# A change to a kernel

A Trainium2 kernel in Tile for eight cores. Each change is traced through the code before it is run; then its result is given, and at the end why.

## The inputs

From the reference program:

~~~python
kernel_name = 'mk_macaron_d1_jaxref_r8_fc11b5'
_drawn_inputs = setup_float32
def setup_float32(seed: int=0):
    np.random.seed(seed)
    _w = jnp.asarray
    def _L0_attn_setup():
        import math
        import jax, jax.numpy as jnp
        import numpy as np
        EMBED_DIM = 128
        NUM_HEADS = 16
        HEAD_DIM = EMBED_DIM // NUM_HEADS
        def _xavier(key, fan_in, fan_out):
            lim = math.sqrt(6.0 / (fan_in + fan_out))
            return jax.random.uniform(key, (fan_out, fan_in), jnp.float32, -lim, lim)
        key = jax.random.key(0)
        kx, kq, kk, kv, ko = jax.random.split(key, 5)
        B, L = (4, 256)
        x = jax.random.normal(kx, (B, L, EMBED_DIM), jnp.float32)
        return {'x': x, 'wq': _xavier(kq, EMBED_DIM, EMBED_DIM), 'bq': jnp.zeros((EMBED_DIM,), jnp.float32), 'wk': _xavier(kk, EMBED_DIM, EMBED_DIM), 'bk': jnp.zeros((EMBED_DIM,), jnp.float32), 'wv': _xavier(kv, EMBED_DIM, EMBED_DIM), 'bv': jnp.zeros((EMBED_DIM,), jnp.float32), 'wo': _xavier(ko, EMBED_DIM, EMBED_DIM), 'bo': jnp.zeros((EMBED_DIM,), jnp.float32)}
    _L0_attn_in = _L0_attn_setup()
    def _L0_ffn_setup():
        import jax, jax.numpy as jnp
        import numpy as np
        EMB = 128
        FF = 4 * EMB
        def _ternary(w):
            scale = jnp.maximum(jnp.mean(jnp.abs(w)), 1e-08)
            w_t = jnp.clip(jnp.round(w / scale), -1.0, 1.0)
            return w + jax.lax.stop_gradient(w_t - w)
        key = jax.random.key(0)
        kx, k1, k2, kb1, kb2 = jax.random.split(key, 5)
        x = jax.random.normal(kx, (4, 256, EMB), dtype=jnp.float32)
        lim1 = 1.0 / np.sqrt(EMB)
        lim2 = 1.0 / np.sqrt(FF)
        W1 = jax.random.uniform(k1, (FF, EMB), jnp.float32, -lim1, lim1)
        b1 = jax.random.uniform(kb1, (FF,), jnp.float32, -lim1, lim1)
        W2 = jax.random.uniform(k2, (EMB, FF), jnp.float32, -lim2, lim2)
        b2 = jax.random.uniform(kb2, (EMB,), jnp.float32, -lim2, lim2)
        return {'x': x, 'W1': W1, 'b1': b1, 'W2': W2, 'b2': b2}
    _L0_ffn_in = _L0_ffn_setup()
    _d = {'L0_attn_x': _L0_attn_in['x'], 'L0_attn_wq': _L0_attn_in['wq'], 'L0_attn_bq': _L0_attn_in['bq'], 'L0_attn_wk': _L0_attn_in['wk'], 'L0_attn_bk': _L0_attn_in['bk'], 'L0_attn_wv': _L0_attn_in['wv'], 'L0_attn_bv': _L0_attn_in['bv'], 'L0_attn_wo': _L0_attn_in['wo'], 'L0_attn_bo': _L0_attn_in['bo'], 'L0_ffn_W1': _L0_ffn_in['W1'], 'L0_ffn_b1': _L0_ffn_in['b1'], 'L0_ffn_W2': _L0_ffn_in['W2'], 'L0_ffn_b2': _L0_ffn_in['b2']}
    _x0 = _d['L0_attn_x']
    _d['L0_attn_x'] = jax.random.normal(jax.random.fold_in(jax.random.key(0), 1), (16, 512, 128), dtype=_x0.dtype)
    del _x0
    return _d
def setup_float32(seed=0):
    import zlib
    import numpy as np
    out = dict(_drawn_inputs(seed))
    spreads = {'L0_attn_bq': (0.0, 0.8),
     'L0_attn_bk': (0.0, 2.0),
     'L0_attn_bv': (0.0, 0.8),
     'L0_attn_bo': (0.0, 2.0)}
    factors = {'L0_attn_wq': 8.0,
     'L0_attn_wk': 8.0,
     'L0_attn_wv': 8.0,
     'L0_attn_wo': 8.0,
     'L0_ffn_b1': 8.0,
     'L0_ffn_b2': 64.0}
    for name, (base, spread) in spreads.items():
        noise = np.random.default_rng([zlib.crc32(name.encode()), seed]).standard_normal(out[name].shape)
        drawn = base * np.exp(spread * noise) if base else spread * noise
        out[name] = jnp.asarray(drawn.astype(out[name].dtype))
    for name, factor in factors.items():
        out[name] = (out[name] * factor).astype(out[name].dtype)
    return out
def setup_inputs():
    return {k: jnp.asarray(v).astype(jnp.bfloat16) for k, v in setup_float32(0).items()}
~~~

## The kernel

This version passes the check below.

~~~python
import concourse.bass as bass
import concourse.tile as tile
from concourse import mybir
from concourse.masks import make_identity
F32 = mybir.dt.float32
F16 = mybir.dt.float16
U32 = mybir.dt.uint32
I32 = mybir.dt.int32
U16 = mybir.dt.uint16
BF16 = mybir.dt.bfloat16
ALU = mybir.AluOpType
ACT = mybir.ActivationFunctionType
AX = mybir.AxisListType
MS = 64.0
SHIFT = 70.0
ZMAX = 1e33
def input_shard_spec():
    return {"L0_attn_x": (("core_a", "core_b", "hbm"), None, None)}
def kernel(tc, ins, outs):
    nc = tc.nc
    x, out = ins["L0_attn_x"], outs[0]
    NB = x.shape[0]
    E = mybir.EngineType
    with (
        tc.tile_pool(name="const", bufs=1) as cp,
        tc.tile_pool(name="work", bufs=2) as wp,
        tc.tile_pool(name="pp", bufs=7) as pp,
        tc.tile_pool(name="psS", bufs=2, space=bass.MemoryType.PSUM) as psS,
        tc.tile_pool(name="psM", bufs=3, space=bass.MemoryType.PSUM) as psM,
        tc.manual_schedule(engines={E.PE, E.Activation, E.DVE, E.Pool}),
    ):
        xin = [cp.tile([128, 4, 128], BF16, name=f"xin{b}") for b in range(NB)]
        xv = [x[b].rearrange("(p c) d -> p c d", c=4) for b in range(NB)]
        w1 = cp.tile([128, 4, 128], BF16, name="w1")
        w2 = cp.tile([128, 512], BF16, name="w2")
        wl = {n: cp.tile([128, 128], BF16, name=n) for n in ("wq", "wk", "wv", "wo")}
        b1b = cp.tile([128, 4], BF16, name="b1b")
        b2b = cp.tile([128, 128], BF16, name="b2b")
        bob = cp.tile([128, 128], BF16, name="bob")
        brow = cp.tile([1, 1, 128], BF16, name="brow")
        bvc = cp.tile([128, 1], BF16, name="bvc")
        nc.scalar.dma_start(out=w1[:], in_=ins["L0_ffn_W1"].rearrange("(p c) d -> p c d", c=4))
        nc.sync.dma_start(out=xin[0][:], in_=xv[0])
        nc.sync.dma_start(out=w2[:], in_=ins["L0_ffn_W2"][:, :])
        nc.scalar.preload_act_table_set("gelu_and_others")
        nc.scalar.dma_start(out=xin[1][:], in_=xv[1])
        nc.sync.dma_start(out=b1b[:], in_=ins["L0_ffn_b1"].rearrange("(p c) -> p c", c=4))
        nc.sync.dma_start(out=b2b[:], in_=ins["L0_ffn_b2"][:].partition_broadcast(128))
        for n in ("wk", "wq", "wv", "wo"):
            nc.sync.dma_start(out=wl[n][:], in_=ins["L0_attn_" + n][:, :])
        nc.sync.dma_start(out=brow[:, 0, :], in_=ins["L0_attn_bq"].rearrange("(o e) -> o e", o=1))
        nc.sync.dma_start(out=bvc[:], in_=ins["L0_attn_bv"].rearrange("(e o) -> e o", o=1))
        nc.sync.dma_start(out=bob[:], in_=ins["L0_attn_bo"][:].partition_broadcast(128))
        wz = cp.tile([128, 512], BF16, name="wz")
        nc.vector.memset(wz[:].bitcast(U32), 0)
        def warm(n, pool=psM):
            pw = pool.tile([128, 512], F32, tag="A" if pool is psM else "S", name="pw")
            for _ in range(n):
                nc.tensor.matmul(out=pw[:], lhsT=wz[:, 0:128], rhs=wz[:], start=True, stop=True)
        idb = cp.tile([128, 128], BF16, name="idb")
        make_identity(nc, idb[:])
        nhalf = cp.tile([128, 4], F32, name="nhalf")
        nc.gpsimd.memset(nhalf[:], -0.5)
        wqk = cp.tile([128, 2, 2, 8, 16], BF16, name="wqk")
        nc.vector.memset(wqk[:].rearrange("p a g j i -> p (a g j i)").bitcast(U32), 0)
        nmax = []
        for i in range(2):
            t = cp.tile([128, 2, 16, 16], BF16, name=f"nmax{i}")
            nc.vector.memset(t[:].rearrange("p a h i -> p (a h i)").bitcast(U32), 0)
            nmax.append(t)
        onesf = cp.tile([128, 128], F32, name="onesf")
        nc.vector.memset(onesf[:], 1.0 / 65536.0)
        c256 = cp.tile([128, 128], BF16, name="c256")
        nc.vector.memset(c256[:], 1.0 / 256.0)
        c128 = cp.tile([128, 128], BF16, name="c128")
        nc.vector.memset(c128[:], 1.0 / 128.0)
        browp = cp.tile([1, 3, 16, 16], F16, name="browp")
        nc.vector.memset(browp[:].rearrange("p a h i -> p (a h i)").bitcast(U32), 0)
        idh = cp.tile([128, 128], F16, name="idh")
        nc.gpsimd.tensor_copy(out=idh[:], in_=idb[:])
        vx = cp.tile([128, NB * 16, 4, 9], F16, name="vx")
        nc.gpsimd.memset(vx[:, :, :, 8:9], 1.0)
        kt = []
        for b in range(NB):
            t = cp.tile([128, 4, 16, 16], F16, name=f"kt{b}")
            nc.gpsimd.memset(t[:].rearrange("p c h i -> p (c h i)").bitcast(U32), 0)
            kt.append(t)
        negm = cp.tile([128, 1], F16, name="negm")
        nc.gpsimd.memset(negm[:], -1.0 / 512.0)
        def stats(st, xs, c):
            nc.vector.bn_stats(out=st[:, c, :], in_=xs[:, c, :])
        def rstd(mv, st, rs, c0, n):
            for c in range(c0, c0 + n):
                nc.vector.bn_aggr(out=mv[:, c, :], in_=st[:, c, :])
            nc.vector.tensor_scalar(out=rs[:, c0 : c0 + n], in0=mv[:, c0 : c0 + n, 1], scalar1=1e-5, scalar2=None, op0=ALU.add)
            nc.gpsimd.tensor_tensor(out=rs[:, c0 : c0 + n], in0=rs[:, c0 : c0 + n], in1=nhalf[:, :n], op=ALU.pow)
        def ln_tiles(n, tag):
            return [wp.tile([128, n, k] if k else [128, n], F32, tag=f"{tag}{nm}", name=nm) for nm, k in (("st", 6), ("mv", 2), ("rs", 0))]
        def ln_stats(xs, n, tag):
            st, mv, rs = ln_tiles(n, tag)
            for c0 in range(0, n, 2):
                stats(st, xs, c0)
                stats(st, xs, c0 + 1)
                rstd(mv, st, rs, c0, 2)
            return mv, rs
        def normalize(xs, n, tag, mv, rs, eng):
            xn = wp.tile([128, n, 128], F16, tag=tag + "xn", name="xn")
            for c in range(n):
                eng.tensor_scalar(out=xn[:, c, :], in0=xs[:, c, :], scalar1=mv[:, c, 0:1], scalar2=rs[:, c : c + 1],
                                  op0=ALU.subtract, op1=ALU.mult)
            return xn
        def turn(xn, n):
            ptt = psM.tile([128, n, 128], F16, tag="A", name="ptt")
            for c in range(n):
                nc.tensor.transpose(ptt[:, c, :], xn[:, c, :], idh[:])
            return ptt
        def ln_apply(xs, n, tag, mv, rs, xT=None):
            ptt = turn(normalize(xs, n, tag, mv, rs, nc.vector), n)
            if xT is None:
                xT = cp.tile([128, n, 128], F16, name=tag + "xT")
            nc.vector.tensor_copy(out=xT[:], in_=ptt[:])
            return xT
        def begin_hidden(n):
            return [begin_pair(n, c0) for c0 in (0, 2)]
        def begin_pair(n, c0):
            pair = psS.tile([128, 2, 512 if n > 2 else n * 128], F32, tag="S", name="ph")
            ph = pair[:, :, : n * 128]
            w = 1 if n > 2 else 2
            for c in range(0, 2, w):
                nc.tensor.matmul(out=ph[:, c : c + w, :], lhsT=b1T[:], rhs=idb[0:4, c0 + c : c0 + c + w].unsqueeze(2).to_broadcast([4, w, n * 128]),
                                 start=True, stop=False)
            return ph
        def hidden(xT, n, tag, phs=None):
            hs = wp.tile([128, 4, n, 128], F16, tag=tag + "h", name="hs")
            for c0 in (0, 2):
                yield hidden_pair(xT, n, hs, c0, phs[c0 // 2] if phs else begin_pair(n, c0))
        def hidden_pair(xT, n, hs, c0, ph=None):
            biased = ph is not None
            if not biased:
                pair = psS.tile([128, 2, 512 if n > 2 else n * 128], F32, tag="S", name="ph")
                ph = pair[:, :, : n * 128]
            for c in range(2):
                nc.tensor.matmul(out=ph[:, c, :], lhsT=w1T[:, c0 + c, :], rhs=xT.rearrange("p n t -> p (n t)"), start=not biased, stop=(not biased or c == 1 or n > 2))
            if biased:
                nc.scalar.activation(out=hs[:, c0 : c0 + 2].rearrange("p c n t -> p c (n t)"), in_=ph, func=ACT.Gelu)
            else:
                for c in range(2):
                    nc.scalar.activation(out=hs[:, c0 + c].rearrange("p n t -> p (n t)"), in_=ph[:, c, :], func=ACT.Gelu, bias=b1f[:, c0 + c : c0 + c + 1])
            return hs
        def hidden_b(xT, n, tag):
            hs = wp.tile([128, 4, n, 128], F16, tag=tag + "h", name="hs")
            for c0 in (0, 2):
                yield hidden_pair(xT, n, hs, c0)
        def all_of(gen):
            r = None
            for r in gen:
                pass
            return r
        def project_out(hs, n, py, resid):
            nc.tensor.matmul(out=py[:], lhsT=c256[:], rhs=b2b[:].unsqueeze(1).to_broadcast([128, n, 128]), start=True, stop=False)
            if resid is not None:
                nc.tensor.matmul(out=py[:], lhsT=idb[:], rhs=resid, start=False, stop=False)
            yield
            for c in range(4):
                for t in range(n):
                    nc.tensor.matmul(out=py[:, t, :], lhsT=hs[:, c, t, :], rhs=w2T[:, c, :], start=False, stop=(c == 3 and t == n - 1))
                yield
        wsum = cp.tile([128, 2], F32, name="wsum")
        thr = cp.tile([128, 2], F32, name="thr")
        nthr = cp.tile([128, 2], F32, name="nthr")
        def tern_sum(w, i, name):
            junk = cp.tile([128, 512], BF16, name=name + "j")
            nc.scalar.activation(out=junk[:], in_=w, func=ACT.Abs, accum_out=wsum[:, i : i + 1])
            pm = psM.tile([128, 512], F32, tag="A", name="pm")
            nc.tensor.matmul(out=pm[:, 0:1], lhsT=onesf[:], rhs=wsum[:, i : i + 1], start=True, stop=True)
            return pm
        def tern_cut(w, i, val, name, pm, between=None):
            nc.vector.tensor_scalar(out=thr[:, i : i + 1], in0=pm[:, 0:1], scalar1=1e-8, scalar2=0.5, op0=ALU.max, op1=ALU.mult)
            nc.vector.tensor_scalar(out=nthr[:, i : i + 1], in0=thr[:, i : i + 1], scalar1=-1.0, scalar2=None, op0=ALU.mult)
            pos = cp.tile([128, 512], BF16, name=name + "p")
            nc.vector.tensor_scalar(out=pos[:], in0=w, scalar1=thr[:, i : i + 1], scalar2=val, op0=ALU.is_gt, op1=ALU.mult)
            if between is not None:
                between()
            neg = cp.tile([128, 512], BF16, name=name + "n")
            nc.vector.tensor_scalar(out=neg[:], in0=w, scalar1=nthr[:, i : i + 1], scalar2=val, op0=ALU.is_lt, op1=ALU.mult)
            t = cp.tile([128, 512], BF16, name=name + "t")
            nc.vector.tensor_tensor(out=t[:], in0=pos[:], in1=neg[:], op=ALU.subtract)
            return t
        w1f = w1[:].rearrange("p c d -> p (c d)")
        warm(7)
        mv0, rs0 = ln_stats(xin[0], 4, "l10")
        pm1 = tern_sum(w1f, 0, "t1")
        warm(2)
        pm2 = tern_sum(w2[:], 1, "t2")
        warm(3)
        b1f = cp.tile([128, 4], F32, name="b1f")
        nc.gpsimd.tensor_copy(out=b1f[:], in_=b1b[:])
        xn0 = wp.tile([128, 4, 128], F16, tag="l10xn", name="xn")
        nmr = cp.tile([128, 4], F32, name="nmr")
        def apply0(c0):
            nc.vector.scalar_tensor_tensor(out=nmr[:, c0 : c0 + 2], in0=mv0[:, c0 : c0 + 2, 0], scalar=-1.0, in1=rs0[:, c0 : c0 + 2], op0=ALU.mult, op1=ALU.mult)
            for c in range(c0, c0 + 2):
                nc.scalar.activation(out=xn0[:, c, :], in_=xin[0][:, c, :], func=ACT.Identity, scale=rs0[:, c : c + 1], bias=nmr[:, c : c + 1])
        st1, mv1, rs1 = ln_tiles(4, "l11")
        stats(st1, xin[1], 0)
        stats(st1, xin[1], 1)
        apply0(0)
        stats(st1, xin[1], 2)
        stats(st1, xin[1], 3)
        t1 = tern_cut(w1f, 0, 1.0, "t1", pm1, lambda: apply0(2))
        w1T = cp.tile([128, 4, 128], F16, name="w1T")
        pt = psM.tile([128, 4, 128], BF16, tag="A", name="pt1")
        for c in range(4):
            nc.tensor.transpose(pt[:, c, :], t1[:, c * 128 : (c + 1) * 128], idb[:])
        nc.scalar.copy(out=w1T[:], in_=pt[:])
        ptt = turn(xn0, 4)
        xT1 = [cp.tile([128, 4, 128], F16, name=f"l1{b}xT") for b in range(NB)]
        nc.vector.tensor_copy(out=xT1[0][:], in_=ptt[:])
        rstd(mv1, st1, rs1, 0, 4)
        ids = cp.tile([128, 128], BF16, name="ids")
        nc.gpsimd.tensor_scalar(out=ids[:], in0=idb[:], scalar1=1.0 / MS, scalar2=0.0, op0=ALU.mult, op1=ALU.add)
        one1 = cp.tile([1, 1], F16, name="one1")
        nc.gpsimd.memset(one1[:], 1.0)
        nc.gpsimd.memset(browp[:, 1, :, 8:9], MS)
        nc.gpsimd.memset(browp[:, 2, :, 8:9], -SHIFT / MS)
        nc.gpsimd.tensor_scalar(out=browp[:, 0, :, 0:8], in0=brow[:, 0, :].rearrange("p (h i) -> p h i", h=16),
                                scalar1=0.25, scalar2=0.0, op0=ALU.mult, op1=ALU.add)
        bvb = cp.tile([128, 128], BF16, name="bvb")
        nc.gpsimd.tensor_copy(out=bvb[:], in_=bvc[:].to_broadcast([128, 128]))
        hs0 = all_of(hidden_b(xT1[0][:], 4, "f"))
        t2 = tern_cut(w2[:], 1, 0.5, "t2", pm2)
        p3 = psM.tile([128, 4, 128], BF16, tag="A", name="pt3")
        for i, n in enumerate(("wq", "wk", "wv", "wo")):
            nc.tensor.transpose(p3[:, i, :], wl[n][:], idb[:])
        py0 = psM.tile([128, 4, 128], F32, tag="po", bufs=1, name="py0")
        out0 = project_out(hs0, 4, py0, xin[0][:])
        next(out0)
        w2T = cp.tile([128, 4, 128], F16, name="w2T")
        pt = psM.tile([128, 4, 128], BF16, tag="A", name="pt2")
        t2v = t2[:].rearrange("d (p c) -> d c p", c=4)
        for c in range(4):
            nc.tensor.transpose(pt[:, c, :], t2v[:, c, :], idb[:])
        xn1 = wp.tile([128, 4, 128], F16, tag="l11xn", name="xn")
        def apply1(c0):
            for c in range(c0, c0 + 2):
                nc.vector.tensor_scalar(out=xn1[:, c, :], in0=xin[1][:, c, :], scalar1=mv1[:, c, 0:1], scalar2=rs1[:, c : c + 1], op0=ALU.subtract, op1=ALU.mult)
        apply1(0)
        nc.vector.tensor_copy(out=w2T[:], in_=pt[:])
        apply1(2)
        next(out0)
        next(out0)
        ptt = turn(xn1, 4)
        nc.vector.tensor_copy(out=xT1[1][:], in_=ptt[:])
        next(out0)
        next(out0)
        hs1 = all_of(hidden_b(xT1[1][:], 4, "f"))
        pb = psM.tile([128, 512], F32, tag="A", name="pb")
        for i in range(3):
            for g in range(2):
                nc.tensor.matmul(out=pb[:, i * 2 + g : i * 2 + g + 1], lhsT=browp[:, i, g * 8 : g * 8 + 8, :].rearrange("p j i -> p (j i)"),
                                 rhs=one1[:], start=True, stop=True)
        ptb = psM.tile([4, 128], BF16, tag="A", name="ptb")
        nc.tensor.transpose(ptb[:], b1b[:], idb[:])
        b1T = cp.tile([4, 128], BF16, name="b1T")
        mv, rs = ln_stats(py0, 4, "l20")
        for i in range(2):
            nc.vector.tensor_scalar(
                out=wqk[:, i, :, :, 0:8],
                in0=p3[:, i, :].rearrange("p (g j i) -> p g j i", g=2, j=8),
                scalar1=0.25 if i == 0 else 1.0, scalar2=None, op0=ALU.mult,
            )
        wkvo = cp.tile([128, 3, 128], BF16, name="wkvo")
        nc.vector.tensor_copy(out=wkvo[:], in_=p3[:, 1:4, :])
        bqk = cp.tile([128, 6], F32, name="bqk")
        nc.vector.tensor_copy(out=bqk[:], in_=pb[:, 0:6])
        mask = cp.tile([128, 8], F32, name="mask")
        nc.vector.tensor_reduce(out=mask[:], in_=idb[:].rearrange("p (j i) -> p j i", j=8), axis=AX.X, op=ALU.add)
        nc.vector.tensor_copy(out=b1T[:], in_=ptb[:])
        nc.scalar.preload_act_table_set("exp_and_others")
        xn = normalize(py0, 4, "l20", mv, rs, nc.vector)
        x1 = [cp.tile([128, 4, 128], F32, name=f"x1_{b}") for b in range(NB)]
        nc.scalar.copy(out=x1[0][:], in_=py0[:])
        py1 = psM.tile([128, 4, 128], F32, tag="A", name="py1")
        all_of(project_out(hs1, 4, py1, xin[1][:]))
        nc.scalar.copy(out=x1[1][:], in_=py1[:])
        kT = [cp.tile([128, 2, 512], F16, name=f"k{b}") for b in range(NB)]
        kBD = cp.tile([128, NB * 16, 512], F16, name="kBD")
        kS = cp.tile([128, NB * 16, 64], F16, name="kS")
        qA = cp.tile([128, NB * 2, 512], F16, name="qA")
        xTs = [cp.tile([128, 4, 128], F16, name=f"xT2{b}") for b in range(NB)]
        xTc = [cp.tile([128, 4, 128], F16, name=f"xTc{b}") for b in range(NB)]
        def center(b, xn, nxh=None):
            pm = psM.tile([128, 512], F32, tag="A", name="pmean")
            for c in range(4):
                nc.tensor.matmul(out=pm[:, 0:1], lhsT=xn[:, c, :], rhs=negm[:], start=(c == 0), stop=(c == 3))
            if nxh is not None:
                nc.vector.tensor_copy(out=nxh[:], in_=pm[:, 0:1])
            nxb = wp.tile([128, 1], F32, tag="nxb", name="nxb")
            nc.vector.tensor_copy(out=nxb[:], in_=pm[:, 0:1])
            return nxb
        def project(b, i, g, on_act):
            dst = (qA[:, 2 * b + g, :], kT[b][:, g, :])[i]
            src = (xTs, xTc)[i][b]
            pq = psM.tile([128, 512], F32, tag="A", name="pq")
            nc.tensor.matmul(out=pq[:], lhsT=wqk[:, i, g].rearrange("p j i -> p (j i)"),
                             rhs=src[:].rearrange("p n t -> p (n t)"), start=True, stop=True)
            bias = bqk[:, i * 2 + g : i * 2 + g + 1]
            if on_act:
                nc.scalar.activation(out=dst, in_=pq[:], func=ACT.Identity, bias=bias)
            else:
                nc.vector.tensor_scalar(out=dst, in0=pq[:], scalar1=bias, scalar2=None, op0=ALU.add)
        def spread(b, h, eng):
            eng.tensor_scalar(out=kBD[:, 16 * b + h, :], in0=kT[b][:, h // 8, :], scalar1=mask[:, h % 8 : h % 8 + 1], scalar2=0.0, op0=ALU.mult, op1=ALU.add)
        def begin_rows(nxh):
            pk = psM.tile([128, 4, 128], F32, tag="A", name="pk")
            nc.tensor.matmul(out=pk[:], lhsT=nxh[:].to_broadcast([128, 128]), rhs=wkvo[:, 0, :].unsqueeze(1).to_broadcast([128, 4, 128]),
                             start=True, stop=False)
            return pk
        def key_rows(b, pk=None):
            src = xTs[b] if pk is not None else xTc[b]
            first = pk is None
            if first:
                pk = psM.tile([128, 4, 128], F32, tag="A", name="pk")
            for c in range(4):
                nc.tensor.matmul(out=pk[:, c, :], lhsT=src[:, c, :], rhs=wkvo[:, 0, :], start=first, stop=first or c == 3)
            return pk[:].rearrange("p c (h i) -> p c h i", h=16)
        def key_squares(b, sq, src, gs, on_act):
            hs_ = slice(8 * gs[0], 8 * gs[-1] + 8)
            if on_act:
                nc.scalar.activation(out=sq[:, :, hs_, :], in_=src[:, :, hs_, :], func=ACT.Square)
                nc.scalar.copy(out=kt[b][:, :, hs_, 0:8], in_=src[:, :, hs_, :])
            else:
                nc.vector.tensor_copy(out=kt[b][:, :, hs_, 0:8], in_=src[:, :, hs_, :])
                nc.gpsimd.tensor_tensor(out=sq[:, :, hs_, :], in0=kt[b][:, :, hs_, 0:8], in1=kt[b][:, :, hs_, 0:8], op=ALU.mult)
        def select(b, sq, gs):
            nh = 8 * len(gs)
            k = kt[b][:, :, 8 * gs[0] : 8 * gs[0] + nh, :]
            n = wp.tile([128, 4, nh], F32, tag=f"n{nh}", name="n")
            nc.vector.tensor_reduce(out=n[:], in_=sq[:, :, 8 * gs[0] : 8 * gs[0] + nh, :], axis=AX.X, op=ALU.add)
            yield
            m = wp.tile([128, 2, nh], U16, tag=f"m{nh}", name="m")
            nc.vector.tensor_tensor(out=m[:], in0=n[:, 2:4], in1=n[:, 0:2], op=ALU.is_gt)
            n2 = wp.tile([128, 2, nh], F32, tag=f"n2{nh}", name="n2")
            nc.vector.tensor_tensor(out=n2[:], in0=n[:, 2:4], in1=n[:, 0:2], op=ALU.max)
            nc.vector.copy_predicated(out=k[:, 0:2, :, 0:8], mask=m[:].unsqueeze(3).to_broadcast([128, 2, nh, 8]), data=k[:, 2:4, :, 0:8])
            yield
            m2 = wp.tile([128, nh], U16, tag=f"m2{nh}", name="m2")
            nc.vector.tensor_tensor(out=m2[:], in0=n2[:, 1], in1=n2[:, 0], op=ALU.is_gt)
            nc.vector.copy_predicated(out=k[:, 0, :, 0:8], mask=m2[:].unsqueeze(2).to_broadcast([128, nh, 8]), data=k[:, 1, :, 0:8])
            yield
            ptt = psM.tile([128, len(gs), 128], F16, tag="A", name="pks")
            for i in range(len(gs)):
                nc.tensor.transpose(ptt[:, i, :], k[:, 0, 8 * i : 8 * i + 8, :].rearrange("p j i -> p (j i)"), idh[:])
            nc.vector.tensor_copy(out=ks[b][:, gs[0] : gs[0] + len(gs), :], in_=ptt[:].rearrange("p g (k o) -> p g k o", o=2)[:, :, :, 0])
            yield
        ks = [cp.tile([128, 2, 64], F16, name=f"ks{b}") for b in range(NB)]
        ready = set()
        def spread_s(b, h, eng):
            ready.add((b, h))
            eng.tensor_scalar(out=kS[:, 16 * b + h, :], in0=ks[b][:, h // 8, :], scalar1=mask[:, h % 8 : h % 8 + 1], scalar2=0.0, op0=ALU.mult, op1=ALU.add)
        def values(b, on_act):
            pv = psM.tile([128, 4, 128], F32, tag="A", name="pv")
            for c in range(4):
                nc.tensor.matmul(out=pv[:, c, :], lhsT=xTs[b][:, c, :], rhs=wkvo[:, 1, :], start=True, stop=True)
            for c in range(4):
                src = pv[:, c].rearrange("p (h i) -> p h i", h=16)
                dst = vx[:, 16 * b : 16 * b + 16, c, 0:8]
                if on_act:
                    nc.scalar.copy(out=dst, in_=src)
                else:
                    nc.vector.tensor_copy(out=dst, in_=src)
        units = [(0, 0, 2), (0, 2, 2), (1, 0, 2), (1, 2, 1), (1, 3, 1)]
        LAST = units[-1]
        items = [(u, tuple(range(h, h + 2 // u[2]))) for u in units for h in range(0, 16, 2 // u[2])]
        qBt, pos_, Ps = {}, {}, {}
        x2 = {u: cp.tile([128, u[2], 128], F32, name=f"x2{i}") for i, u in enumerate(units)}
        xT3t = [cp.tile([128, 4, 128], F16, name=f"xT3{b}") for b in range(NB)]
        xT3 = {(b, c0, n): xT3t[b][:, c0 : c0 + n, :] for b, c0, n in units}
        zmax = cp.tile([128, len(units)], F32, name="zmax")
        def search(u, h, w):
            b, c0, n = u
            nm = nmax[units.index(u) % 2]
            for qc in range(n):
                c = c0 + qc
                pa = psM.tile([128, w, 64], F32, tag="A", name="pa")
                nc.tensor.matmul(out=pa[:], lhsT=qA[:, 2 * b + h // 8, c * 128 : c * 128 + 128], rhs=kS[:, 16 * b + h : 16 * b + h + w, :], start=True, stop=True)
                nc.vector.tensor_reduce(out=nm[:, qc, h : h + w, 8], in_=pa[:], axis=AX.X, op=ALU.max, negate=True)
        def shifted(u, g, heads):
            b, c0, n = u
            nm = nmax[units.index(u) % 2]
            pq = psM.tile([128, n * 128], F32, tag="A", name="pqB")
            for qc in range(n):
                nc.tensor.matmul(out=pq[:, qc * 128 : qc * 128 + 128], lhsT=nm[:, qc, 8 * g : 8 * g + 8, :].rearrange("p j i -> p (j i)"),
                                 rhs=ids[:], start=True, stop=True)
            t = wp.tile([128, n * 128], F16, tag="qB", bufs=4, name="qB")
            nc.vector.scalar_tensor_tensor(out=t[:], in0=pq[:], scalar=bqk[:, 4 + g : 5 + g], in1=qA[:, 2 * b + g, c0 * 128 : (c0 + n) * 128],
                                           op0=ALU.add, op1=ALU.add)
            for h in heads:
                qBt[u, h] = t
        def scores(u, hs_):
            b, c0, n = u
            s = psS.tile([128, len(hs_), 4, n * 128], F32, tag="S", name="s")
            for i, h in enumerate(hs_):
                for kc in range(4):
                    nc.tensor.matmul(out=s[:, i, kc, :], lhsT=kBD[:, 16 * b + h, kc * 128 : kc * 128 + 128], rhs=qBt[u, h][:], start=True, stop=True)
            P = pp.tile([128, len(hs_), 4, n * 128], BF16, tag="P", name="P")
            nc.scalar.activation(out=P[:], in_=s[:], func=ACT.Exp)
            for i, h in enumerate(hs_):
                Ps[u, h] = P[:, i]
        def weigh(u, hs_):
            b, c0, n = u
            if hs_[0] == 0:
                pos_[u] = psM.tile([128, n, 16, 9], F32, tag="po", bufs=1, name="po")
            for h in hs_:
                for qc in range(n):
                    for kc in range(4):
                        nc.tensor.matmul(out=pos_[u][:, qc, h, :], lhsT=Ps[u, h][:, kc, qc * 128 : qc * 128 + 128],
                                         rhs=vx[:, 16 * b + h, kc, :], start=(kc == 0), stop=(kc == 3))
        def finish(u, po, check, lnt=None):
            b, c0, n = u
            i = units.index(u)
            rz = wp.tile([128, n, 16], F32, tag="rz" if lnt is None else "rzl", name="rz")
            nc.vector.reciprocal(out=rz[:], in_=po[:, :, :, 8])
            on = wp.tile([128, n, 16, 8], F16, tag="on" if lnt is None else "onl", name="on")
            nc.vector.tensor_tensor(out=on[:], in0=po[:, :, :, 0:8], in1=rz[:].unsqueeze(3).to_broadcast([128, n, 16, 8]), op=ALU.mult)
            if check:
                nc.vector.tensor_reduce(out=zmax[:, i : i + 1], in_=po[:, :, :, 8], axis=AX.XY, op=ALU.max)
            yield
            if i < 2:
                yield
            ptt = psM.tile([128, n, 128], F16, tag="A", name="pot")
            for qc in range(n):
                nc.tensor.transpose(ptt[:, qc, :], on[:, qc].rearrange("p h i -> p (h i)"), idh[:])
            oT = wp.tile([128, n, 128], F16, tag="oT" if lnt is None else "oTl", name="oT")
            nc.vector.tensor_copy(out=oT[:], in_=ptt[:])
            yield
            pz = psM.tile([128, n, 128], F32, tag="A", name="pz")
            for qc in range(n):
                nc.tensor.matmul(out=pz[:, qc, :], lhsT=oT[:, qc, :], rhs=wkvo[:, 2, :], start=True, stop=True)
            nc.vector.tensor_tensor(out=x2[u][:], in0=pz[:], in1=x1[b][:, c0 : c0 + n, :], op=ALU.add)
            if lnt is None:
                yield
            st, mv, rs = lnt or ln_tiles(n, "l3")
            for c in range(n):
                stats(st, x2[u], c)
            rstd(mv, st, rs, 0, n)
            yield
            if lnt is None:
                if i < 2:
                    yield
                    yield
                yield
                yield from apply3(u, mv, rs)
        def apply3(u, mv, rs):
            xn = normalize(x2[u], u[2], "l3", mv, rs, nc.vector)
            yield
            if units.index(u) < 3:
                yield
            ptt = turn(xn, u[2])
            nc.vector.tensor_copy(out=xT3[u], in_=ptt[:])
        def prepare(b, xn):
            ptt = turn(xn, 4)
            nc.vector.tensor_copy(out=xTs[b][:], in_=ptt[:])
            yield
            nxb = center(b, xn)
            yield
            nc.vector.tensor_scalar(out=xTc[b][:], in0=xTs[b][:], scalar1=nxb[:, 0:1], scalar2=None, op0=ALU.add)
            yield
            sq = wp.tile([128, 4, 16, 8], F32, tag="sq", name="sq")
            key_squares(b, sq, key_rows(b), (0, 1), False)
            yield
            project(b, 1, 0, False)
            yield
            later = list(range(16))
            def key():
                if later:
                    spread(b, later.pop(0), nc.gpsimd)
            t = select(b, sq, (0, 1))
            next(t)
            key()
            yield
            project(b, 1, 1, True)
            key()
            yield
            next(t)
            next(t)
            key()
            yield
            key()
            yield
            next(t)
            key()
            yield
            project(b, 0, 0, False)
            for h in range(4):
                spread_s(b, h, nc.gpsimd)
            yield
            for h in range(4, 8):
                spread_s(b, h, nc.gpsimd)
            key()
            yield
            key()
            yield
            project(b, 0, 1, False)
            key()
            yield
            small = list(range(8, 16))
            while small or later:
                for h in small[:2]:
                    spread_s(b, h, nc.gpsimd)
                del small[:2]
                key()
                yield
                if len(later) == 5:
                    values(b, False)
        nm2 = cp.tile([128, 4, 8, 16], BF16, name="nm2")
        nc.gpsimd.memset(nm2[:].rearrange("p c h i -> p (c h i)").bitcast(U32), 0)
        def redo(us, lnt):
            pall = cp.tile([128, NB * 16, 4, 9], F32, name="pall")
            qs = cp.tile([128, 512], F16, name="qs")
            qc_ = cp.tile([128, 512], F16, name="qc_")
            kc_ = cp.tile([128, 512], F16, name="kc_")
            vc = cp.tile([128, 4, 9], F16, name="vc")
            mx = cp.tile([128, 4], BF16, name="mx")
            Pr = cp.tile([128, 4, 512], BF16, name="Pr")
            bs = sorted({u[0] for u in us})
            with tc.For_i(2 * bs[0], 2 * bs[-1] + 2, 1) as bg:
                nc.vector.tensor_copy(out=qc_[:], in_=qA[:, bass.ds(bg, 1), :].rearrange("p o k -> p (o k)"))
                with tc.For_i(0, 8, 1) as j:
                    nc.vector.tensor_copy(out=kc_[:], in_=kBD[:, bass.ds(bg * 8 + j, 1), :].rearrange("p o k -> p (o k)"))
                    for qc in range(4):
                        pa = psM.tile([128, 512], F32, tag="A", name="ra")
                        nc.tensor.matmul(out=pa[:], lhsT=qc_[:, qc * 128 : qc * 128 + 128], rhs=kc_[:], start=True, stop=True)
                        nc.vector.tensor_reduce(out=mx[:, qc : qc + 1], in_=pa[:], axis=AX.X, op=ALU.max, negate=True)
                    nc.vector.tensor_copy(out=nm2[:, :, bass.ds(j, 1), 8], in_=mx[:].unsqueeze(2))
                pq = psM.tile([128, 512], F32, tag="A", name="rqB")
                for qc in range(4):
                    nc.tensor.matmul(out=pq[:, qc * 128 : qc * 128 + 128], lhsT=nm2[:, qc].rearrange("p j i -> p (j i)"),
                                     rhs=ids[:], start=True, stop=True)
                nc.vector.tensor_tensor(out=qs[:], in0=pq[:], in1=qc_[:], op=ALU.add)
                with tc.For_i(0, 8, 1) as j:
                    nc.vector.tensor_copy(out=kc_[:], in_=kBD[:, bass.ds(bg * 8 + j, 1), :].rearrange("p o k -> p (o k)"))
                    nc.vector.tensor_copy(out=vc[:], in_=vx[:, bass.ds(bg * 8 + j, 1), :, :].rearrange("p o c i -> p (o c) i"))
                    for half in range(2):
                        s = psS.tile([128, 2, 512], F32, tag="S", name="rs")
                        for i in range(2):
                            kc = half * 2 + i
                            nc.tensor.matmul(out=s[:, i, :], lhsT=kc_[:, kc * 128 : kc * 128 + 128], rhs=qs[:], start=True, stop=True)
                        nc.scalar.activation(out=Pr[:, half * 2 : half * 2 + 2, :], in_=s[:], func=ACT.Exp)
                    po = psM.tile([128, 4, 9], F32, tag="A", name="rpo")
                    for qc in range(4):
                        for kc in range(4):
                            nc.tensor.matmul(out=po[:, qc, :], lhsT=Pr[:, kc, qc * 128 : qc * 128 + 128], rhs=vc[:, kc, :],
                                             start=(kc == 0), stop=(kc == 3))
                    nc.vector.tensor_copy(out=pall[:, bass.ds(bg * 8 + j, 1), :, :].rearrange("p o c i -> p (o c) i"), in_=po[:])
            for b, c0, n in us:
                all_of(finish((b, c0, n), pall[:, 16 * b : 16 * b + 16, c0 : c0 + n, :].rearrange("p h c i -> p c h i"), False, lnt))
        def flagged(i, n):
            big = wp.tile([128, n], F32, tag=f"big{i}", name="big")
            nc.vector.tensor_scalar(out=big[:], in0=zmax[:, i : i + n], scalar1=ZMAX, scalar2=None, op0=ALU.is_gt)
            yield
            pf = psM.tile([128, 512], F32, tag="A", name="pf")
            nc.tensor.matmul(out=pf[0:1, 0:n], lhsT=one_col[:], rhs=big[:], start=True, stop=True)
            flag = wp.tile([1, 1], I32, tag=f"flag{i}", name="flag")
            nc.vector.tensor_reduce(out=flag[:], in_=pf[0:1, 0:n], axis=AX.X, op=ALU.max)
            flags[i] = flag
            yield
        flags = {}
        def guard(flag, us, table, lnt=None):
            v = nc.values_load(flag[0:1, 0:1], skip_runtime_bounds_check_because="only compared with zero")
            with tc.If(v > 0, preferred_fallthrough_block=False):
                redo(us, lnt)
                nc.scalar.preload_act_table_set(table)
        one_col = cp.tile([128, 1], F32, name="one_col")
        nc.gpsimd.memset(one_col[:], 1.0)
        ptt = turn(xn, 4)
        nxh = cp.tile([128, 1], F16, name="nxh")
        nxb = center(0, xn, nxh)
        pk = begin_rows(nxh)
        warm(1, psS)
        nc.vector.tensor_copy(out=xTs[0][:], in_=ptt[:])
        nc.vector.tensor_scalar(out=xTc[0][:], in0=xTs[0][:], scalar1=nxb[:, 0:1], scalar2=None, op0=ALU.add)
        st, mv, rs = ln_tiles(4, "l21")
        for c in range(4):
            stats(st, x1[1], c)
        sq0 = wp.tile([128, 4, 16, 8], F32, tag="sq", name="sq")
        src = key_rows(0, pk)
        key_squares(0, sq0, src, (0,), True)
        project(0, 0, 0, True)
        project(0, 1, 0, True)
        key_squares(0, sq0, src, (1,), True)
        warm(4, psS)
        sel = select(0, sq0, (0,))
        next(sel)
        next(sel)
        next(sel)
        rstd(mv, st, rs, 0, 4)
        next(sel)
        project(0, 1, 1, True)
        project(0, 0, 1, True)
        spread_s(0, 0, nc.vector)
        spread_s(0, 1, nc.vector)
        plan = []
        for u, hs_ in [(units[0], range(8, 16))] + [(u, range(g * 8, g * 8 + 8)) for u in units[1:] for g in range(2)]:
            w = 4
            for h in hs_[::w]:
                plan.append((search, (u, h, w), w * u[2] // 2))
            plan.append((shifted, (u, hs_[0] // 8, hs_), 0))
        nxt = 8
        def ahead():
            nonlocal nxt
            fn, args, n = plan.pop(0)
            fn(*args)
            nxt += n
        def target(k):
            return k + 11
        search(units[0], 0, 2)
        values(0, True)
        warm(1, psS)
        spread(0, 0, nc.vector)
        for h in range(2, 8):
            spread_s(0, h, nc.vector if h < 4 else nc.gpsimd)
        shifted(units[0], 0, (0, 1))
        spread(0, 1, nc.vector)
        search(units[0], 2, 2)
        for h in range(2, 8):
            spread(0, h, nc.gpsimd)
        xn = wp.tile([128, 4, 128], F16, tag="l21xn", name="xn")
        def apply2(c0):
            for c in range(c0, c0 + 2):
                nc.gpsimd.tensor_scalar(out=xn[:, c, :], in0=x1[1][:, c, :], scalar1=mv[:, c, 0:1], scalar2=rs[:, c : c + 1], op0=ALU.subtract, op1=ALU.mult)
        apply2(0)
        sel = select(0, sq0, (1,))
        def steps(n):
            for _ in range(n):
                next(sel)
        wob = cp.tile([128, 128], F32, name="wob")
        def constant():
            pz = psM.tile([128, 128], F32, tag="A", name="pz")
            nc.tensor.matmul(out=pz[:], lhsT=c128[:], rhs=bob[:], start=True, stop=False)
            nc.tensor.matmul(out=pz[:], lhsT=bvb[:], rhs=wkvo[:, 2, :], start=False, stop=True)
            nc.scalar.copy(out=wob[:], in_=pz[:])
        start = {
            7: [constant],
            0: [lambda: shifted(units[0], 0, (2, 3)), lambda: steps(1)],
            1: [lambda: search(units[0], 4, 4)],
            2: [lambda: shifted(units[0], 0, range(4, 8)), lambda: steps(2)],
            4: [lambda: steps(1)],
        }
        background = [prepare(1, xn)]
        ov = out.rearrange("(r b) (p c) d -> b p r c d", b=NB, c=4)
        def mine(b, c0, n, py, us):
            m = cp.tile([128, n, 128], BF16, name=f"mine{b}{c0}")
            for u in us:
                part = slice(u[1] - c0, u[1] - c0 + u[2])
                nc.vector.tensor_tensor(out=m[:, part, :], in0=py[:, part, :], in1=x2[u][:], op=ALU.add)
            return b, c0, n, m
        def send(b, c0, n, m):
            every = cp.tile([128, 8, n * 128], BF16, name=f"every{b}{c0}")
            with tc.collective(replica_groups=[list(range(8))], shared_outs=[every[:]], sems=1) as cc:
                (recv,) = cc.sems
                cc.remote_dma_broadcast_einops(every[:], m[:].rearrange("p n d -> p (n d)"), remote_sem=recv, repeat="R p f -> S p R f")
                cc.wait_inc(recv, 16, acquire=[every[:]])
            nc.sync.dma_start(out=ov[b][:, :, c0 : c0 + n, :], in_=every[:].rearrange("p r (c d) -> p r c d", c=n))
        def second(t):
            f = flagged(0, 2)
            yield
            next(f)
            next(t)
            yield
            next(f)
            for _ in t:
                yield
            warm(2)
            guard(flags[0], units[:2], "exp_and_others")
            nc.scalar.preload_act_table_set("gelu_and_others")
            py = psM.tile([128, 4, 128], F32, tag="A", name="py")
            h = hidden(xT3t[0][:], 4, "f")
            o = project_out(next(h), 4, py, None)
            next(h)
            nc.scalar.preload_act_table_set("exp_and_others")
            for _ in range(3):
                next(o)
            yield
            next(o)
            next(o)
            m = mine(0, 0, 4, py, units[:2])
            yield
            yield
            send(*m)
        def third(t):
            f = flagged(2, 2)
            next(f)
            next(t)
            yield
            next(f)
            for _ in t:
                yield
        waiting = []
        hold = 0
        for k, (u, h) in enumerate(items):
            scores(u, h)
            waiting.append((u, h))
            for f in start.get(k, ()):
                f()
            if k == 8:
                for b in range(NB):
                    nc.gpsimd.tensor_tensor(out=x1[b][:], in0=x1[b][:], in1=wob[:].unsqueeze(1).to_broadcast([128, 4, 128]), op=ALU.add)
            if k == 4:
                for h in range(8, 16):
                    spread_s(0, h, nc.vector if h < 12 else nc.gpsimd)
                apply2(2)
                for h in range(10, 16):
                    spread(0, h, nc.gpsimd)
            if k in (5, 6):
                spread(0, k + 3, nc.vector)
            if k > 4 and plan and nxt <= target(k):
                fn, (u2, h2, w2), n2 = plan[0]
                if fn is shifted or (u2[0], h2 + w2 - 1) in ready:
                    ahead()
            for t in background[:2] if k > 7 else ():
                try:
                    next(t)
                except StopIteration:
                    background.remove(t)
            if hold:
                hold -= 1
                continue
            for _ in range(1 + (k % 2 == 0 or k > 56)):
                if len(waiting) > 2:
                    pu, ph = waiting.pop(0)
                    weigh(pu, ph)
                    if ph[-1] == 15:
                        t = finish(pu, pos_[pu], True)
                        next(t)
                        background.insert(0, second(t) if pu == units[1] else third(t) if pu == units[3] else t)
                        hold = 2
                        break
        for t in background:
            all_of(t)
        nc.scalar.preload_act_table_set("gelu_and_others")
        guard(flags[2], units[2:4], "gelu_and_others")
        warm(1)
        weigh(*waiting[0])
        weigh(*waiting[1])
        lnt = ln_tiles(1, "l4")
        t = finish(LAST, pos_[LAST], True, lnt)
        next(t)
        hs = wp.tile([128, 4, 3, 128], F16, tag="f2h", name="hs")
        hidden_pair(xT3t[1][:, 0:3, :], 3, hs, 0)
        ph = begin_pair(3, 2)
        next(t)
        hidden_pair(xT3t[1][:, 0:3, :], 3, hs, 2, ph)
        f = flagged(4, 1)
        next(f)
        next(t)
        next(f)
        py = psM.tile([128, 3, 128], F32, tag="po", bufs=1, name="py")
        o = project_out(hs, 3, py, None)
        for _ in range(3):
            next(o)
        warm(1)
        all_of(o)
        warm(1)
        guard(flags[4], [LAST], "gelu_and_others", lnt)
        phs = begin_hidden(1)
        every = cp.tile([128, 8, 2, 128], BF16, name="every12")
        every0 = cp.tile([128, 8, 256], BF16, name="every10")
        with tc.collective(replica_groups=[list(range(8))], shared_outs=[every0[:], every[:]], sems=3) as cc:
            last = apply3(LAST, *lnt[1:])
            next(last)
            m = mine(1, 0, 2, py[:, 0:2, :], units[2:3])[3]
            cc.remote_dma_broadcast_einops(every0[:], m[:].rearrange("p n d -> p (n d)"), remote_sem=cc.sems[0], repeat="R p f -> S p R f")
            all_of(last)
            m = mine(1, 2, 1, py[:, 2:3, :], units[3:4])[3]
            cc.remote_dma_broadcast_einops(every[:, :, 0, :], m[:, 0, :], remote_sem=cc.sems[1], repeat="R p f -> S p R f")
            hs = all_of(hidden(xT3[LAST], 1, "f3", phs))
            py = psM.tile([128, 1, 128], F32, tag="A", name="py")
            all_of(project_out(hs, 1, py, None))
            m = mine(1, 3, 1, py, [LAST])[3]
            cc.remote_dma_broadcast_einops(every[:, :, 1, :], m[:, 0, :], remote_sem=cc.sems[2], repeat="R p f -> S p R f")
            cc.wait_inc(cc.sems[0], 16, acquire=[every0[:]])
            nc.sync.dma_start(out=ov[1][:, :, 0:2, :], in_=every0[:].rearrange("p r (c d) -> p r c d", c=2))
            cc.wait_inc(cc.sems[1], 16, acquire=[every[:, :, 0, :]])
            cc.wait_inc(cc.sems[2], 16, acquire=[every[:, :, 1, :]])
        nc.sync.dma_start(out=ov[1][:, :, 2:4, :], in_=every[:])
~~~

## The check

Each version is built for the chip and then run in the instruction-level simulator with its race detector on. The run must end, and the outputs must be finite and agree with the reference within bounds. A version can fail by a data race, a semaphore race, a deadlock, NaN or inf, wrong values, a read of memory that it has not written, or a refusal by the build. The simulator fills memory that was never written with NaN and refuses most reads of bytes that still belong to an earlier tile. Tile gives a tile its slot at its first write; tiles of one tag take their slots in the order in which the code first writes them, while other ready work may be reordered; a deadlock over slots is found when the kernel is built.

## Change 1, to the kernel above

~~~diff
--- before.py
+++ after.py
@@ -24,7 +24,7 @@
     with (
         tc.tile_pool(name="const", bufs=1) as cp,
         tc.tile_pool(name="work", bufs=2) as wp,
-        tc.tile_pool(name="pp", bufs=7) as pp,
+        tc.tile_pool(name="pp", bufs=14) as pp,
         tc.tile_pool(name="psS", bufs=2, space=bass.MemoryType.PSUM) as psS,
         tc.tile_pool(name="psM", bufs=3, space=bass.MemoryType.PSUM) as psM,
         tc.manual_schedule(engines={E.PE, E.Activation, E.DVE, E.Pool}),
@@ -696,6 +696,8 @@
             next(f)
             for _ in t:
                 yield
+        def lag(k):
+            return 2 + min(max(k - 8, 0) // 3, 8) if k < 34 else max(2, 10 - (k - 34) * 2 // 3)
         waiting = []
         hold = 0
         for k, (u, h) in enumerate(items):
@@ -726,8 +728,8 @@
             if hold:
                 hold -= 1
                 continue
-            for _ in range(1 + (k % 2 == 0 or k > 56)):
-                if len(waiting) > 2:
+            for _ in range(1 + (k % 2 == 0 or k > 40)):
+                if len(waiting) > lag(k):
                     pu, ph = waiting.pop(0)
                     weigh(pu, ph)
                     if ph[-1] == 15:
@@ -738,6 +740,8 @@
                         break
         for t in background:
             all_of(t)
+        while len(waiting) > 2:
+            weigh(*waiting.pop(0))
         nc.scalar.preload_act_table_set("gelu_and_others")
         guard(flags[2], units[2:4], "gelu_and_others")
         warm(1)
~~~

### Trace

1. Hunks, in order.
 - `bufs=7` becomes `bufs=14` in pool `pp`: tag "P", SBUF.
 - A new `lag(k)`: host arithmetic, no instruction.
 - The pop loop: `k > 56` becomes `k > 40`, and `> 2` becomes `> lag(k)`. This moves `weigh` (reads P and vx, writes PSUM tag "po") and the start of `finish` for units 0 and 1.
 - A new `while len(waiting) > 2` after the loop: more `weigh` calls, with no `finish`.

2. Space. P is `[128, len(hs_), 4, n * 128]` BF16. With n=2 and one head it takes 4*256*2 = 2048 B; with n=1 and two heads also 2048 B. Fourteen slots take 28 KiB, a growth of 14 KiB. The large const tiles are kBD at 32 KiB, the `every` tiles at 16 KiB, and kt, kT, x1, x2, kS, qA, pall and Pr at about 4 KiB each; const comes to roughly 125 KiB. The work pool is about 35 KiB. The sum is near 190 KiB against the roughly 208 KiB that the Trainium skill's SBUF page calls usable, a margin of well over 5 KiB. PSUM is untouched: psS 2 × 2 banks, "A" 3, "po" 1.

3. Does `waiting` ever outgrow 14 P slots? There, an Exp would wait on a `weigh` placed later on PE. Items: units 0, 1, 2 have 16 each (k 0–15, 16–31, 32–47), units 3 and 4 have 8 each (48–55, 56–63). `lag` is 2 up to k=10, 3 at 11, 4 at 14, 5 at 17, 6 at 20, 7 at 23, 8 at 26, 9 at 29 and 10 at 32–35; then 9, 8, 8, 7, 6, 6, 5, 4, 4, 3, and 2 from 46.
 - First trips: length 3 after the append, one pop, 2 left. At k=11 there is no pop: 3.
 - k=20 leaves 6. At k=21 item 15 is popped, `finish` of unit 0 starts, `hold = 2`. k=22 and 23 leave 7 and 8; at k=24, 9 becomes 7.
 - k=33 leaves 10, after a peak of 11. k=36: 11 to 9; k=38: 10 to 8; k=39 pops item 31 and starts unit 1's `finish`.
 - k=40, 41 hold: 9, 10. k=42: 11 to 9; k=43: 8; 44: 7; 45: 6; 46: 5; 47: 4; 48: 3; k=49 pops items 46 and 47, leaving 2 and starting unit 2's `finish`.
 - k=52: 5 to 3; 53: 2; k=57 pops item 55, starting unit 3's `finish`. k=60: 5 to 3; k=61: 2; k=63 leaves 2.
The peak is 11, so Exp k reuses the slot of item k-14, whose `weigh` already stands earlier on PE. No cycle here.

4. Could the new `while` swallow a head 15 without `finish`? The loop ends with length 2, so it makes no trip, and `waiting[0]`, `waiting[1]` are items 62 and 63 of LAST as before.

5. Is "po" (bufs=1) reopened before it is read? Unit 1 first writes it at k=24, after the `next(t)` of k=21 has traced `reciprocal`, `on` and `zmax`; unit 2 at k=42 after 39; unit 3 at k=52 after 49; unit 4 at k=60 after 57. The first `next(t)` holds every read of `po`.

6. Do the shifted generators starve, since `background[:2]` runs only two? Unit 0's `finish` runs k=22 to 31 beside `prepare`, which keeps its own pace. `second` runs from k=40: it ends unit 1's `finish` and calls `guard` at k=50, runs `mine` at k=51 and `send` at k=53. Unit 2's `finish` runs k=50 to 56. `third` runs k=58 to 63 and sets `flags[2]` at k=59, before `guard(flags[2], ...)`. At most two are active at once. xT3t[0] is complete at k=50: unit 0 wrote its half at k=31.

7. `second` keeps `py` in tag "A" from k=50 to 51. Can three slots jam? Between lie at most one `ahead` tile (unit 4, n=1, or a `shifted`) and unit 2's `pz`. That is two other tiles, both consumed by DVE at once. Three slots hold them, even if slots rotate strictly.

8. Are other inputs outlived? qB is read only by `scores`, whose place does not move; nmax follows `plan`, which is unchanged. vx for b=1 is written by `values(b, False)` in `prepare`, before any unit 2 weigh. The groups in one "po" bank still run four kc matmuls from `start=(kc == 0)` to `stop` before the next; the skill's PSUM page has matmuls complete in program order and warns of two open groups, which never arise.

9. Forecast: only the distance between Exp and weigh changes, and values do not depend on it. The riskiest access is the Exp's write into a recycled P slot; the peak of 11 against `bufs=14` closes it. What remains is the unformed exact space sum and the moved `guard`, neither showing a fault. A pass is expected.

Verdict before the run: it passes the check (chance of passing: 90 in 100).

### Result

The version deadlocked.

~~~text
concourse.bass_interp.DeadlockException: Deadlock detected!
Tile oT_1747 (needed by I-1647, BassTileConditionalBlock from kernel.py::571) is waiting for a slot of tag 'oT' (without tag= or offset=, a tile's tag is its name) of pool 'work' (bufs=2); only 1 of that tag's slots is held (by oT_1631), but this control-flow block can't start until as many are free as its body uses.
If the tiles on a line above must be live at the same time, raise bufs= for their tag or give some of them another tag.
Core 0, ins I-1799, InstLoadActFuncSet from kernel.py::676 deadlocked waiting for instruction I-1647, BassTileConditionalBlock from kernel.py::571 to start in instruction I-1799
Core 0, ins I-1803, InstMatmult from kernel.py::130 deadlocked waiting for instruction I-1647, BassTileConditionalBlock from kernel.py::571 to start in instruction I-1803
Core 0, ins I-1803, InstMatmult from kernel.py::130 deadlocked waiting for instruction I-1719, InstMatmult from kernel.py::548 to start in instruction I-1803
Core 0, ins I-1804, InstMatmult from kernel.py::130 deadlocked waiting for instruction I-1719, InstMatmult from kernel.py::548 to start in instruction I-1804
Core 0, ins I-1804, InstMatmult from kernel.py::130 deadlocked waiting for instruction I-1803, InstMatmult from kernel.py::130 to start in instruction I-1804
Core 0, ins I-1805, InstMatmult from kernel.py::143 deadlocked waiting for instruction I-1797, InstTensorCopy from kernel.py::460 to complete in instruction I-1805
Core 0, ins I-1805, InstMatmult from kernel.py::143 deadlocked waiting for instruction I-1768, InstTensorCopy from kernel.py::460 to complete in instruction I-1805
Core 0, ins I-1805, InstMatmult from kernel.py::143 deadlocked waiting for instruction I-1719, InstMatmult from kernel.py::548 to start in instruction I-1805
Core 0, ins I-1805, InstMatmult from kernel.py::143 deadlocked waiting for instruction I-1804, InstMatmult from kernel.py::130 to start in instruction I-1805
[cut]
~~~

## Trying a fix

The message says that the block at 571, the `tc.If` of `guard`, needs free slots of tag "oT" and that `oT_1631` holds one of two. Its body `redo(units[:2])` calls `finish` twice, hence two "oT" tiles. Unit 1's `finish` starts at k=39, so `second` reaches `guard(flags[0], ...)` at k=50. With `k > 40`, k=49 pops items 46 and 47, and unit 2's `finish` goes in at `background[0]`. At k=50 it writes its `oT` just before that guard; its `pz` matmuls, the readers, come at k=51, behind the block on PE. So the block waits for a release that waits for the block. The moved pops, by `lag(k)` and `k > 40`, set it off. A repair must supply a third slot; one more `oT` buffer does so without moving any `weigh`. `rz` and `on` have been read before the guard. The message is cut.

~~~diff
--- before.py
+++ after.py
@@ -432,5 +432,5 @@
             for qc in range(n):
                 nc.tensor.transpose(ptt[:, qc, :], on[:, qc].rearrange("p h i -> p (h i)"), idh[:])
-            oT = wp.tile([128, n, 128], F16, tag="oT" if lnt is None else "oTl", name="oT")
+            oT = wp.tile([128, n, 128], F16, tag="oT" if lnt is None else "oTl", bufs=3, name="oT")
             nc.vector.tensor_copy(out=oT[:], in_=ptt[:])
             yield
~~~

With three slots, unit 2's `oT` keeps one and the body's two find the others free, so the block starts and the `pz` matmuls follow. At the two later guards every `pz` that reads an `oT` already stands earlier on PE. The cost is 512 bytes per partition for "oT" and 256 for "oTl", small beside the estimated margin. The remaining risk is a second slot conflict around k=50 to 53, such as tag "A" with `py` open, hidden by this stop. Chance of passing: 85 in 100.

The patched version passed the check.

The run confirms that a third slot frees the block, and no second conflict shows; the patched version was not run on a chip. The patch cures the fault for the check and gives up no part of the change, only SBUF. "A repair must supply a third slot" is too strong: by the same rule, moving the guard, together with the end of unit 1's `finish` before it, ahead of the start of unit 2's `finish` would also free the block. Moving it only ahead of the `oT` write would not, because unit 2's `on`, written at k=49 and read by the transposes of k=50, would then hold one of the two slots that the body needs. "oTl" needed no third buffer.

## Why change 1 failed

Rule, from the message: a control-flow block cannot start until as many slots of a tag are free as its body uses, so a tile whose last reader stands behind the block can hold it up for good. Before the change order protected these lines: item 31 pops at k=33 there, so `second` reaches its guard at k=44, six items before unit 2 writes its `oT`.

On a chip. The build stops while the instructions are being ordered, so no program exists and nothing reaches a chip.

The trace in hindsight. Step 6 placed both events and passed over them: "Unit 2's `finish` runs k=50 to 56" and "calls `guard` at k=50". Its question was only whether generators starve. It took no account of the slots that a conditional block needs and a half-run generator may hold.

The printed code shows them. In `finish`, `nc.vector.tensor_copy(out=oT[:], in_=ptt[:])` is followed by `yield` before the `pz` matmuls, and `wp` has `bufs=2`. Listing the live tiles at k=50 gives the missing one.

Step 7 examined only tag "A" around `py`, after the block. Step 9 wrote that the moved `guard` showed no fault, though no step had followed the tiles live across it. The pop and yield counts of steps 3 and 6 recount correctly, and the patched version keeps them all.

To carry over. When a change shifts when interleaved generators advance, list for each conditional block the tiles already written whose last reader is traced after it. Add the slots that the block's body uses for other tiles than these, per tag, and compare the sum with `bufs`.
